# Idle memsets on the GpSimd queue between the row gathers, with a scratch buffer for them

A Trainium2 kernel in raw Bass, reviewed for correctness before it was run.

## The reference

~~~python
import numpy as np
import jax
import jax.numpy as jnp
def _softmax(x, axis=-1):
    return jax.nn.softmax(x, axis=axis)
def _gelu(x):
    return jax.nn.gelu(x, approximate=True)
def _silu(x):
    return jax.nn.silu(x)
def _sigmoid(x):
    return jax.nn.sigmoid(x)
def _layernorm(x, axis=-1, eps=1e-05):
    m = jnp.mean(x, axis=axis, keepdims=True)
    v = jnp.var(x, axis=axis, keepdims=True)
    return (x - m) / jnp.sqrt(v + eps)
def _scatter_add(tgt, idx, src, axis=0):
    return tgt.at[idx].add(src)
def _segment_sum(src, seg, n):
    return jax.ops.segment_sum(src, seg, n)
kernel_name = 'mk_gnn_resnorm_d1_gnn_r8_827ac8'
def setup_inputs(seed: int=0):
    np.random.seed(seed)
    _w = jnp.asarray
    def _rec_inputs():
        import jax
        import jax.numpy as jnp
        _gk = jax.random.key(seed)
        x = -0.000202 + 1 * jax.random.normal(jax.random.fold_in(_gk, 1), (12500, 64), jnp.float32)
        src = jax.random.randint(jax.random.fold_in(_gk, 2), (200000,), 0, 12500, jnp.int32)
        dst = jnp.minimum((12500 * jax.random.uniform(jax.random.fold_in(_gk, 3), (200000,)) ** 2.0).astype(jnp.int32), 99999)
        _o = jnp.argsort(dst, stable=True)
        src = src[_o]
        dst = dst[_o]
        edge_attr_41 = -0.000138925 + 0.999911 * jax.random.normal(jax.random.fold_in(_gk, 12), (200000, 41), jnp.float32)
        return (x, src, dst, edge_attr_41)
    x, src, dst, edge_attr_41 = _rec_inputs()
    def _L0_gnn_setup():
        import jax, jax.numpy as jnp
        import numpy as np
        N_NODES = 12500
        N_EDGES = 150000
        NODE_F = 64
        EDGE_F = 41
        EPS = 1e-05
        def _bn(x, gamma, beta):
            m = x.mean(axis=0)
            v = x.var(axis=0)
            return gamma * (x - m) * jax.lax.rsqrt(v + EPS) + beta
        key = jax.random.key(seed)
        ks = jax.random.split(key, 12)
        cat = 2 * NODE_F + EDGE_F
        return {'node_feats': jax.random.normal(ks[0], (N_NODES, NODE_F), dtype=jnp.float32), 'edge_feats': jax.random.normal(ks[1], (N_EDGES, EDGE_F), dtype=jnp.float32), 'src': jax.random.randint(ks[2], (N_EDGES,), 0, N_NODES, dtype=jnp.int32), 'dst': jax.random.randint(ks[3], (N_EDGES,), 0, N_NODES, dtype=jnp.int32), 'W1': jax.random.normal(ks[4], (NODE_F, cat), dtype=jnp.float32) / np.sqrt(cat), 'b1': jnp.zeros((NODE_F,), dtype=jnp.float32), 'W2': jax.random.normal(ks[5], (NODE_F, cat), dtype=jnp.float32) / np.sqrt(cat), 'b2': jnp.zeros((NODE_F,), dtype=jnp.float32), 'g1': jnp.ones((NODE_F,), dtype=jnp.float32), 'bt1': jnp.zeros((NODE_F,), dtype=jnp.float32), 'g2': jnp.ones((NODE_F,), dtype=jnp.float32), 'bt2': jnp.zeros((NODE_F,), dtype=jnp.float32), 'g3': jnp.ones((NODE_F,), dtype=jnp.float32), 'bt3': jnp.zeros((NODE_F,), dtype=jnp.float32)}
    _L0_gnn_all = _L0_gnn_setup()
    _L0_gnn_in = {k: v for k, v in _L0_gnn_all.items() if k in ('W1', 'b1', 'W2', 'b2', 'g1', 'bt1', 'g2', 'bt2', 'g3', 'bt3')}
    del _L0_gnn_all
    return {'x': x, 'src': src, 'dst': dst, 'edge_attr_41': edge_attr_41, 'L0_gnn_W1': _L0_gnn_in['W1'], 'L0_gnn_b1': _L0_gnn_in['b1'], 'L0_gnn_W2': _L0_gnn_in['W2'], 'L0_gnn_b2': _L0_gnn_in['b2'], 'L0_gnn_g1': _L0_gnn_in['g1'], 'L0_gnn_bt1': _L0_gnn_in['bt1'], 'L0_gnn_g2': _L0_gnn_in['g2'], 'L0_gnn_bt2': _L0_gnn_in['bt2'], 'L0_gnn_g3': _L0_gnn_in['g3'], 'L0_gnn_bt3': _L0_gnn_in['bt3']}
def reference(x, src, dst, edge_attr_41, L0_gnn_W1, L0_gnn_b1, L0_gnn_W2, L0_gnn_b2, L0_gnn_g1, L0_gnn_bt1, L0_gnn_g2, L0_gnn_bt2, L0_gnn_g3, L0_gnn_bt3):
    import jax
    import jax.numpy as jnp
    def _L0_gnn_ref(node_feats, edge_feats, src, dst, W1, b1, W2, b2, g1, bt1, g2, bt2, g3, bt3):
        import jax, jax.numpy as jnp
        import numpy as np
        N_NODES = 12500
        N_EDGES = 150000
        NODE_F = 64
        EDGE_F = 41
        EPS = 1e-05
        def _bn(x, gamma, beta):
            m = x.mean(axis=0)
            v = x.var(axis=0)
            return gamma * (x - m) * jax.lax.rsqrt(v + EPS) + beta
        total_edge = jnp.concatenate([node_feats[src], node_feats[dst], edge_feats], axis=-1)
        nbr_filter = jax.nn.sigmoid(_bn(total_edge @ W1.T + b1, g1, bt1))
        nbr_core = jax.nn.softplus(_bn(nbr_filter, g2, bt2))
        h = nbr_filter * nbr_core
        agg = jax.ops.segment_sum(h, dst, num_segments=N_NODES)
        new_node = _bn(agg, g3, bt3)
        return node_feats + new_node
    x = _layernorm(x + _L0_gnn_ref(x, edge_attr_41, src, dst, L0_gnn_W1, L0_gnn_b1, L0_gnn_W2, L0_gnn_b2, L0_gnn_g1, L0_gnn_bt1, L0_gnn_g2, L0_gnn_bt2, L0_gnn_g3, L0_gnn_bt3), axis=-1)
    return x
_drawn_inputs = setup_inputs
def setup_inputs(seed=0):
    import zlib
    import numpy as np
    out = dict(_drawn_inputs(seed))
    spreads = {'L0_gnn_b1': (0.0, 2.0),
     'L0_gnn_b2': (0.0, 0.1),
     'L0_gnn_g1': (1.0, 0.6),
     'L0_gnn_bt1': (0.0, 0.8),
     'L0_gnn_g2': (1.0, 0.6),
     'L0_gnn_bt2': (0.0, 2.0),
     'L0_gnn_g3': (1.0, 0.2),
     'L0_gnn_bt3': (0.0, 0.1)}
    factors = {}
    for name, (base, spread) in spreads.items():
        noise = np.random.default_rng([zlib.crc32(name.encode()), seed]).standard_normal(out[name].shape)
        drawn = base * np.exp(spread * noise) if base else spread * noise
        out[name] = jnp.asarray(drawn.astype(out[name].dtype))
    for name, factor in factors.items():
        out[name] = (out[name] * factor).astype(out[name].dtype)
    return out
~~~

## The kernel before

This version passed the check below.

Parts that the change does not touch are left out, as marked.

~~~python
import numpy as np
import concourse.bass as bass
from concourse import mybir
from contextlib import ExitStack
F32 = mybir.dt.float32
I32 = mybir.dt.int32
ALU = mybir.AluOpType
ACT = mybir.ActivationFunctionType
AX = mybir.AxisListType
N_NODES, N_EDGES, F, EDGE_F = 12500, 200000, 64, 41
EPS = 1e-5
P = 128
HALF = 512
TILES = HALF // P
GROUPS = N_EDGES // (2 * HALF)
CHUNK = 3
CHUNKS = GROUPS // CHUNK
T_HALF = (N_EDGES - GROUPS * 2 * HALF) // 2
T_P = 80
T_TILES = T_HALF // T_P
HALVES = 2 * GROUPS + 2
PAIRS_OF = (GROUPS + 1) // 2
MAIN = GROUPS * 2 * HALF
NODE_TILES = -(-N_NODES // P)
N_PAD = NODE_TILES * P
WIN = 84
WINDOWS = -(-N_NODES // WIN)
PAIRS = 7
BLOCKS = NODE_TILES // (2 * PAIRS)
PARTS_OF_BLOCK = [slice(b, min(b + 2, PAIRS)) for b in range(0, PAIRS, 2)]
B_PARTS = len(PARTS_OF_BLOCK)
E_ROWS = 42
Q_ROWS = 76
D_ROWS, D_HALVES = 78, 5
EXP_CAP = 1e18
PLAIN_MAX = 40.0
class Halves:
    def __init__(self, half, tile):
        self.half, self.tile, self.tiles = half, tile, half // tile
FULL, RAGGED = Halves(HALF, P), Halves(T_HALF, T_P)
def after(eng, sem, count):
    if isinstance(count, int) and count <= 0:
        return
    eng.wait_ge(sem, count)
def rounds(eng, total, slots, body):
    for s in range(slots):
        body(s, s, 0)
    turns = total // slots
    with eng.Fori(1, turns) as i:
        for s in range(slots):
            body(i * slots + s, s, i)
    for s in range(total - turns * slots):
        body(turns * slots + s, s, turns)
class Item:
    def __init__(self, c, slot, turn):
        self.c, self.slot, self.turn = c, slot, turn
        ragged = isinstance(c, int) and c == CHUNKS
        self.size, self.groups = (RAGGED, 1) if ragged else (FULL, CHUNK)
    def cols(self, buf):
        return buf[:] if self.size is FULL else buf[:, 0, 0:self.size.half]
def pipeline(eng, slots, lag, body):
    def step(t, s, turn):
        def back(k):
            c = t - k
            if isinstance(c, int) and not 0 <= c <= CHUNKS:
                return None
            return Item(c, (s - k) % slots, turn + (s - k) // slots)
        body(back)
    turns = CHUNKS // slots
    for t in range(3 * slots):
        step(t, t % slots, t // slots)
    with eng.Fori(3, turns) as i:
        for s in range(slots):
            step(i * slots + s, s, i)
    for t in range(turns * slots, CHUNKS + 1 + lag):
        step(t, t % slots, t // slots)
def build(nc, xt, x_nodes, src_t, src_r, dst_t, dst_r, dst_h, dst_hr, e_main,
          x, w_dst, w_src, w_edges, norms, out):
    ctx = ExitStack()
    with ctx:
        def dram(name, shape, dt=F32):
            return nc.dram_tensor(name, shape, dt, kind="Internal").ap()
        q_table = dram("q_table", [N_PAD, F])
        p_table = dram("p_table", [N_PAD, F])
        dst_f = dram("dst_f", [1, N_EDGES])
        base_f = dram("base_f", [1, HALVES])
        base_i = dram("base_i", [1, HALVES], I32)
        reach = dram("reach", [1, HALVES])
        edge_mem = dram("edge_mem", [GROUPS, P, HALF])
        near_mem = dram("near_mem", [GROUPS, P, TILES * WIN])
        edge_mem_r = dram("edge_mem_r", [P, T_HALF])
        def keep(name, shape, dt=F32):
            return ctx.enter_context(nc.sbuf_tensor(name, shape, dt))
        def sem(name):
            return ctx.enter_context(nc.semaphore(name))
        def chunk_of(c):
            return edge_mem[bass.ds(c * CHUNK, CHUNK)].rearrange("k p w -> p k w")
        ident = keep("ident", [P, P])
        fold = keep("fold", [P, P])
        base_s = keep("base_s", [1, HALVES], I32)
        base_c = keep("base_c", [1, CHUNKS + 1, 8], I32)
        flag = keep("flag", [1, 1], I32)
        beyond = keep("beyond", [1, 1])
        flag3 = keep("flag3", [1, 1], I32)
        rel = keep("rel", [P, GROUPS, 2 * TILES])
        rel_r = keep("rel_r", [T_P, 2 * T_TILES])
        dst_tf = keep("dst_tf", [P, GROUPS, 2 * TILES])
        dst_rf = keep("dst_rf", [T_P, 2 * T_TILES])
        iota_row = keep("iota_row", [P, WIN])
        gb = keep("gb", [P, 6])
        bn1 = keep("bn1", [P, 2])
        bn2 = keep("bn2", [P, 2])
        bn3 = keep("bn3", [P, 2])
        tmp = keep("tmp", [P, 12])
        bumps = sem("bumps")
        agg = keep("agg", [P, N_PAD])
        C_SLOTS = 12
        chunks = ctx.enter_context(ExitStack())
        s_all = chunks.enter_context(nc.sbuf_tensor("s_all", [P, C_SLOTS, CHUNK, HALF], F32))
        s_in = [s_all[:, s] for s in range(C_SLOTS)]
        READY_RUNS, GATE_RUNS = (range(18, 24), range(36, 42), range(54, 58)), (
            range(12, 18), range(24, 30), range(30, 36), range(42, 48), range(48, 54), range(58, 64), range(64, CHUNKS + 1))
        READY = [c for run in READY_RUNS for c in run]
        GATED = [c for run in GATE_RUNS for c in run]
        EARLY = 8
        MORE = len(READY) - EARLY
        early = [agg[:, n * CHUNK * HALF:(n + 1) * CHUNK * HALF].rearrange("p (k w) -> p k w", k=CHUNK) for n in range(EARLY)]
        stage = ExitStack()
        with stage:
            def sb(name, shape, dt=F32):
                return stage.enter_context(nc.sbuf_tensor(name, shape, dt))
            S = 4
            src_idx = sb("src_idx", [P, GROUPS, 2 * TILES], I32)
            src_idx_r = sb("src_idx_r", [T_P, 2 * T_TILES], I32)
            rows = [sb(f"rows{s}", [P, TILES, 2, F]) for s in range(S)]
            into_pair = [sb(f"into_z{s}", [P, 2, 2, HALF]) for s in range(2)]
            into_z = [into_pair[s // 2][:, s % 2] for s in range(S)]
            with_w = [sb(f"with_w{s}", [P, 2, F]) for s in range(S)]
            hot = [into_pair[s // 2][0:WIN, s % 2] for s in range(S)]
            e_in = [into_pair[s][WIN:WIN + E_ROWS] for s in range(2)]
            q_in = [with_w[s][0:Q_ROWS] for s in range(S)]
            d_in = sb("d_in", [WIN, 2, 2, HALF])
            near_pair = [sb(f"near_one{s}", [P, 2, TILES, WIN]) for s in range(2)]
            base_all = sb("base_all", [P, HALVES])
            z_pair = [sb(f"z_sb{s}", [P, 2, HALF]) for s in range(2)]
            z_sb = [z_pair[s // 2][:, s % 2] for s in range(S)]
            with_w_all = sb("with_w_all", [P, F])
            qw_in = with_w_all[0:WIN]
            w_both = sb("w_both", [P, 2, P])
            w_q, w_rows = w_both[:, 0], w_both[:, 1]
            stats = sb("stats", [P, GROUPS + 1, 6])
            x_in = [agg[:, n * PAIRS * P:(n + 1) * PAIRS * P].rearrange("p (b w) -> p b w", b=PAIRS) for n in range(BLOCKS)]
            in_sums, in_slots = agg[:, BLOCKS * PAIRS * P:], s_all[:, 7:].rearrange("p s k w -> p (s k w)")
            wide = PAIRS * 2 * P
            both_out = [(in_sums if n < 3 else in_slots)[:, n % 3 * wide:(n % 3 + 1) * wide] if n < 6 else in_slots[:, 3 * wide:4 * wide] for n in range(BLOCKS)]
            both_out = [block.rearrange("p (b k w) -> p b k w", b=PAIRS, k=2) for block in both_out]
            dst_hi = s_all[0:D_ROWS, 0:2].rearrange("p s k w -> p (s k) w")[:, 0:D_HALVES].bitcast(I32)
            dst_hf = s_all[0:D_ROWS, 2:4].rearrange("p s k w -> p (s k) w")[:, 0:D_HALVES]
            n_places = GROUPS * 2 * TILES
            dst_ti = s_all[:, 4:6].rearrange("p s k w -> p (s k w)")[:, 0:n_places].bitcast(I32).rearrange("p (g j) -> p g j", g=GROUPS)
            more = s_all[:, 4:7].rearrange("p s k w -> p (s k w)")
            dst_tri = more[0:T_P, n_places:n_places + 2 * T_TILES].bitcast(I32)
            beside = [more[:, at:at + HALF] for at in range(n_places + 8, n_places + 8 + 5 * HALF, HALF)]
            rows_ahead = [slot.rearrange("p (t h f) -> p t h f", t=TILES, h=2) for slot in beside[0:S]]
            X_GROUPS = 2 * S
            xg = [s_all[:, g // CHUNK, g % CHUNK] for g in range(6)] + [s_all[:, 3, 2], beside[S]]
            TURN_AFTER_BLOCK = {1: (0,), 2: (1,), 3: (2,), 4: (3,), 6: (4, 5)}
            TURN_BEFORE_Z = {0: 6, 2: 7, 4: 8, 5: 9, 6: 10, 7: 11, 9: 12, 10: 13, 11: 14, 13: 15, 14: 16, 16: 17, 17: 18}
            TURNED_BEFORE = 1 + max(TURN_BEFORE_Z.values())
            dst_ri = sb("dst_ri", [2, 1, T_HALF], I32)
            dst_rrf = sb("dst_rrf", [2, 1, T_HALF])
            low = sb("low", [D_ROWS, 3, D_HALVES])
            low_r = sb("low_r", [2, 3, 1])
            low_i = sb("low_i", [D_ROWS, D_HALVES], I32)
            low_ri = sb("low_ri", [2, 1], I32)
            reach_row = sb("reach_row", [1, HALVES])
            farthest = sb("farthest", [1, 1])
            iota_p = sb("iota_p", [P, 1])
            win_col = sb("win_col", [P, WINDOWS])
            z_ps = [stage.enter_context(nc.psum_tensor(f"z_ps{s}", [P, HALF], F32)) for s in range(2)]
            xg_ps = [stage.enter_context(nc.psum_tensor(f"xg_ps{s}", [P, HALF], F32)) for s in range(3)]
            node_ps = stage.enter_context(nc.psum_tensor("node_ps", [P, HALF], F32))
            node_col = node_ps[:, 0:HALVES]
            q_ps = [stage.enter_context(nc.psum_tensor(f"q_ps{s}", [P, 4, 2 * F], F32)) for s in range(2)]
            both_ps = [bank.rearrange("p (b k w) -> p b k w", b=2, k=2) for bank in
                       (q_ps[0][:].rearrange("p b w -> p (b w)"), q_ps[1][:].rearrange("p b w -> p (b w)"), z_ps[0][:], z_ps[1][:])]
            xg_ps.append(q_ps[0][:].rearrange("p b w -> p (b w)"))
            pair = q_ps[0][:, 0, :]
            iota_ps = node_ps[:, HALVES:HALVES + WIN]
            tiles_in, tiles_cast, places_made, iota_set, near_made = (
                sem(n) for n in ("tiles_in", "tiles_cast", "places_made", "iota_set", "near_made"))
            near_stored = [sem(f"near_stored{s}") for s in range(2)]
            src_in, dst_in, w_in, w_in2 = sem("src_in"), sem("dst_in"), sem("w_in"), sem("w_in2")
            x_loaded = [sem(f"x_loaded{n}") for n in range(BLOCKS)]
            q_stored = sem("q_stored")
            projected, v_copied = sem("projected"), sem("v_copied")
            p_copied, p_stored, ones_set = sem("p_copied"), sem("p_stored"), sem("ones_set1")
            dst_cast, lows, bases_out, bases_in, flag_set = (sem(n) for n in ("dst_cast", "lows", "bases_out", "bases_in", "flag_set"))
            made, masks, prep = sem("made"), sem("masks"), sem("prep")
            loaded = [sem(f"loaded{s}") for s in range(2)]
            d_loaded = sem("d_loaded")
            q_low, q_high = ([sem(f"{n}{s}") for s in range(S)] for n in ("q_low", "q_high"))
            gathered = [sem(f"gathered{s}") for s in range(S)]
            ahead = [sem(f"ahead{s}") for s in range(S)]
            z_stored = [sem(f"z_stored{s}") for s in range(2)]
            turned, xg_ready, hot_ready = (
                sem(n) for n in ("turned", "xg_ready", "hot_ready"))
            z_copied, z_counted = sem("z_copied"), sem("z_counted")
            e_ready, e_copied = sem("e_ready"), sem("e_copied")
            z_ahead = sem("z_ahead")
            win_loaded, win_hot, win_used = sem("win_loaded"), sem("win_hot"), sem("win_used")
            aggr, paired, rooted, bn1_steps = sem("aggr"), sem("paired"), sem("rooted"), sem("bn1_steps")
            R_SLOT, R_TURN = GROUPS % S, GROUPS // S
            FETCH_AT = (GROUPS // S * S - 32) // 2
            COUNTED = GROUPS // S * S - S
            summary = stats[:, COUNTED - 1, 3:6]
            late_stats = stats[:].rearrange("p g k -> p (g k)")[:, COUNTED * 6 - 3:]
            summed_up = sem("summed_up")
            def is_ahead(g):
                return isinstance(g, int) and S <= g < 2 * S
            blk = stage.enter_context(nc.Block())
            @blk.sync
            def _(sp):
                sp.dma_start(src_idx[:], src_t).then_inc(src_in, 16)
                sp.dma_start(dst_hi, dst_h).then_inc(dst_in, 16)
                sp.dma_start(dst_ri[:], dst_hr).then_inc(dst_in, 16)
                sp.dma_start(w_q, w_dst).then_inc(w_in, 16)
                for n in range(BLOCKS):
                    sp.dma_start(x_in[n], xt[n]).then_inc(x_loaded[n], 16)
                sp.dma_start(dst_ti, dst_t).then_inc(tiles_in, 16)
                sp.dma_start(dst_tri, dst_r).then_inc(tiles_in, 16)
                sp.wait_ge(dst_cast, 2)
                sp.dma_start(dst_f[:, 0:MAIN].rearrange("a (p w) -> (a p) w", p=D_ROWS),
                             dst_hf.rearrange("p h w -> p (h w)")).then_inc(bases_out, 16)
                sp.dma_start(dst_f[:, MAIN:].rearrange("a (p w) -> (a p) w", p=2), dst_rrf[:, 0, :]).then_inc(bases_out, 16)
                sp.wait_ge(lows, 1)
                for row, main, ragged in ((base_f, low[:, 0, :], low_r[:, 0, :]), (base_i, low_i[:], low_ri[:]),
                                          (reach, low[:, 2, :], low_r[:, 2, :])):
                    sp.dma_start(row[:, 0:2 * GROUPS].rearrange("a (p h) -> (a p) h", p=D_ROWS), main).then_inc(bases_out, 16)
                    sp.dma_start(row[:, 2 * GROUPS:].rearrange("a (p h) -> (a p) h", p=2), ragged).then_inc(bases_out, 16)
                sp.wait_ge(bases_out, 8 * 16)
                sp.dma_start(base_s[:], base_i).then_inc(bases_in, 16)
                sp.dma_start(reach_row[:], reach).then_inc(bases_in, 16)
                sp.dma_start(base_all[:], base_f.rearrange("a h -> (a h)").partition_broadcast(P)).then_inc(bases_in, 16)
                def fetch_ahead(n):
                    c = READY[n] if n < EARLY else GATED[n - EARLY]
                    last = ((c + 1) * CHUNK - 1) // 2
                    for s in range(2):
                        sp.wait_ge(z_stored[s], 16 * ((last - s) // 2 + 1))
                    sp.dma_start(early[n] if n < EARLY else s_in[n - EARLY], chunk_of(c)).then_inc(z_ahead, 16)
                def store_near(j, s):
                    sp.wait_ge(near_made, j + 1)
                    sp.dma_start(near_mem[bass.ds(j * 2, 2)].rearrange("k p w -> p k w"),
                                 near_pair[s][:].rearrange("p k t n -> p k (t n)")).then_inc(near_stored[s], 16)
                def spread_dst(j):
                    after(sp, hot_ready, j * 2)
                    if isinstance(j, int) and j == PAIRS_OF - 1:
                        sp.dma_start(d_in[:, 0], dst_f[:, j * 4 * HALF:MAIN].rearrange("a (h w) -> a h w", h=2).partition_broadcast(WIN)
                                     ).then_inc(d_loaded, 16)
                        sp.dma_start(d_in[:, 1, :, 0:T_HALF], dst_f[:, MAIN:].rearrange("a (h w) -> a h w", h=2).partition_broadcast(WIN)
                                     ).then_inc(d_loaded, 16)
                    else:
                        sp.dma_start(d_in[:].rearrange("p q h w -> p (q h w)"), dst_f[:, bass.ds(j * 4 * HALF, 4 * HALF)].partition_broadcast(WIN)
                                     ).then_inc(d_loaded, 16)
                def four_bases(i):
                    _, bases = nc.values_load_multi_w_load_instructions(
                        base_s[:, bass.ds(i * 2 * S, 2 * S)], engines=[mybir.EngineType.SP], min_val=0, max_val=N_PAD - WIN,
                        skip_runtime_bounds_check_because="the bases are clipped to this range where they are made")
                    return bases
                def load(j, s, bases, general):
                    if isinstance(j, int) and FETCH_AT <= j and 2 * (j - FETCH_AT) < EARLY + C_SLOTS:
                        fetch_ahead(2 * (j - FETCH_AT))
                        fetch_ahead(2 * (j - FETCH_AT) + 1)
                    spread_dst(j)
                    if not isinstance(j, int) or j >= 2:
                        store_near(j - 2, s)
                        sp.wait_ge(e_copied, j * 2 - 2)
                    elif j == 0:
                        sp.wait_ge(ones_set, 2)
                    sp.dma_start(e_in[s], e_main[bass.ds(j, 1)].rearrange("a r q h w -> (a r) q h w")).then_inc(loaded[s], 16)
                    if not general:
                        for q in range(2):
                            sp.dma_start(q_in[2 * s + q][:, 0, :], q_table[bass.ds(bases[4 * s + 2 * q], Q_ROWS), :]).then_inc(q_low[2 * s + q], 16)
                    if general:
                        for q in range(2):
                            with sp.Fori(0, WINDOWS) as w:
                                sp.wait_ge(win_used, (j * 2 + q) * WINDOWS + w + 1)
                                sp.dma_start(qw_in[:], q_table[bass.ds(w * WIN, WIN), :]).then_inc(win_loaded, 16)
                def all_groups(general):
                    if general:
                        for j in range(2):
                            load(j, j, None, True)
                        with sp.Fori(1, FETCH_AT // 2) as i:
                            for s in range(2):
                                load(i * 2 + s, s, None, True)
                        for j in range(FETCH_AT, PAIRS_OF):
                            load(j, j % 2, None, True)
                    else:
                        for j in range(PAIRS_OF):
                            if j % 2 == 0:
                                bases = four_bases(j // 2)
                            load(j, j % 2, bases, False)
                    store_near(PAIRS_OF - 2, PAIRS_OF % 2)
                    sp.wait_ge(near_made, PAIRS_OF)
                    sp.dma_start(near_mem[GROUPS - 1], near_pair[(PAIRS_OF - 1) % 2][:, 0].rearrange("p t n -> p (t n)")
                                 ).then_inc(near_stored[(PAIRS_OF - 1) % 2], 16)
                    for s in range(2):
                        sp.wait_ge(near_stored[s], 16 * ((PAIRS_OF - s + 1) // 2))
                    sp.wait_ge(z_ahead, 16 * (EARLY + C_SLOTS))
                sp.wait_ge(q_stored, 16 * BLOCKS)
                sp.wait_ge(flag_set, 1)
                spread = sp.value_load(flag[:], min_val=0, max_val=1)
                with sp.If(spread < 1):
                    all_groups(False)
                with sp.Else():
                    all_groups(True)
                sp.nop()
            @blk.gpsimd
            def _(gp):
                def gather(g, size, table):
                    s = g % S
                    if g >= 2 * S:
                        gp.wait_ge(turned, g - (2 * S if g < 3 * S else S) + 1)
                    to, done = (rows_ahead[s], ahead[s]) if is_ahead(g) else (rows[s], gathered[s])
                    lists = src_idx[:, g, :] if size is FULL else src_idx_r[:]
                    for t in range(size.tiles):
                        for h in range(2):
                            place = h * size.tiles + t
                            which = lists[:, place:place + 1]
                            gp.indirect_dma_start(out=to[0:size.tile, t, h, :], out_offset=None, in_=table,
                                                  in_offset=bass.IndirectOffsetOnAxis(ap=which, axis=0)).then_inc(done, 16)
                for t in (ident, fold):
                    gp.memset(t[:], 0.0).then_inc(masks, 1)
                gp.iota(iota_row[:], [[1, WIN]], base=0, channel_multiplier=0, allow_small_or_imprecise_dtypes=True).then_inc(made, 1)
                gp.iota(iota_p[:], [[0, 1]], base=0, channel_multiplier=1, allow_small_or_imprecise_dtypes=True).then_inc(made, 1)
                gp.iota(win_col[:], [[WIN, WINDOWS]], base=0, channel_multiplier=1, allow_small_or_imprecise_dtypes=True).then_inc(made, 1)
                for n, (t, off) in enumerate(((ident, 0), (fold, 0), (fold, -F), (fold, F))):
                    gp.wait_ge(masks, 2 + n)
                    gp.affine_select(out=t[:], in_=t[:], compare_op=ALU.not_equal, fill=1.0, base=off,
                                     pattern=[[-1, P]], channel_multiplier=1).then_inc(masks, 1)
                gp.wait_ge(src_in, 16)
                for g in range(X_GROUPS):
                    gather(g, FULL, x)
                gp.wait_ge(p_stored, 16 * BLOCKS)
                for g in range(X_GROUPS, GROUPS):
                    gather(g, FULL, p_table)
                gp.wait_ge(w_in2, (4 + S) * 16)
                gather(GROUPS, RAGGED, p_table)
            @blk.tensor
            def _(pe):
                def turn_x(g):
                    if g < S:
                        pe.wait_ge(gathered[g], 2 * TILES * 16)
                    else:
                        pe.wait_ge(ahead[g - S], 2 * TILES * 16)
                    if g == 0:
                        pe.wait_ge(masks, 6)
                    after(pe, xg_ready, g - 2)
                    for t in range(TILES):
                        mm = pe.transpose(xg_ps[g % 3][:, t * P:(t + 1) * P],
                                          (rows_ahead if g >= S else rows)[g % S][:, t, :, :].rearrange("p h f -> p (h f)"), ident[:])
                    mm.then_inc(turned, 1)
                def turn(g, s, turns, size):
                    lists = turns - (0 if isinstance(g, int) and g < S else 1)
                    pe.wait_ge(gathered[s], lists * 2 * TILES * 16 + 2 * size.tiles * 16)
                    if isinstance(g, int) and g < X_GROUPS + S:
                        pe.wait_ge(xg_ready, X_GROUPS)
                    else:
                        pe.wait_ge(z_copied, g - S + 1)
                    for t in range(size.tiles):
                        mm = pe.transpose(xg_ps[s][:, t * size.tile:(t + 1) * size.tile],
                                          rows[s][0:size.tile, t, :, :].rearrange("p h f -> p (h f)"), ident[0:size.tile, 0:size.tile])
                    mm.then_inc(turned, 1)
                pe.wait_ge(w_in, 16)
                pe.wait_ge(w_in2, (4 + S) * 16)
                for n in range(BLOCKS):
                    pe.wait_ge(x_loaded[n], 16)
                    for i, part in enumerate(PARTS_OF_BLOCK):
                        after(pe, v_copied if i % 2 else p_copied, (n - 1) * 2 + i // 2 + 1)
                        for b in range(part.start, part.stop):
                            mm = pe.matmul(both_ps[i][:, b - part.start], x_in[n][:, b, :], w_both[:], start=True, stop=True)
                        mm.then_inc(projected, 1)
                    for g in TURN_AFTER_BLOCK.get(n, ()):
                        turn_x(g)
                pe.wait_ge(v_copied, 2 * BLOCKS)
                pe.wait_ge(p_copied, 2 * BLOCKS)
                pe.wait_ge(made, 3)
                pe.wait_ge(masks, 6)
                def window(to, s, w, which, height, first, last):
                    for h in range(2):
                        mm = pe.matmul(to[h * F:(h + 1) * F, 0:w], which(h)[0:height], into_z[s][0:height, h, 0:w], start=first, stop=last)
                    return mm
                def z_of(g, s, turns, size, general):
                    w = size.half
                    to = z_ps[s % 2]
                    alone = not (isinstance(g, int) and g < X_GROUPS)
                    after(pe, e_copied, g - 1)
                    if s % 2 == 0:
                        pe.wait_ge(loaded[s // 2], 16 * turns + 16)
                    if not general:
                        pe.wait_ge(q_low[s], 16 * turns + 16)
                        pe.wait_ge(q_high[s], 16 * turns + 16)
                        pe.wait_ge(hot_ready, g + 1)
                        window(to, s, w, lambda h: with_w[s][:, h, :], P, True, alone).then_inc(e_ready if alone else win_used, 1)
                    else:
                        pe.wait_ge(win_loaded, (g * WINDOWS + 1) * 16)
                        pe.wait_ge(win_hot, g * WINDOWS + 1)
                        window(to, s, w, lambda h: with_w_all, P, True, False).then_inc(win_used, 1)
                        with pe.Fori(1, WINDOWS - 1) as k:
                            pe.wait_ge(win_loaded, (g * WINDOWS + k + 1) * 16)
                            pe.wait_ge(win_hot, g * WINDOWS + k + 1)
                            window(to, s, w, lambda h: with_w_all, WIN, False, False).then_inc(win_used, 1)
                        pe.wait_ge(win_loaded, (g + 1) * WINDOWS * 16)
                        pe.wait_ge(win_hot, (g + 1) * WINDOWS)
                        window(to, s, w, lambda h: with_w_all, WIN, False, alone).then_inc(win_used, 1)
                        pe.wait_ge(win_used, (g + 1) * WINDOWS + 1)
                        if alone:
                            pe.sem_inc(e_ready, 1)
                    if not alone:
                        pe.wait_ge(xg_ready, g + 1)
                        pe.matmul(to[:, 0:w], w_rows, xg[g][:, 0:w], start=False, stop=True).then_inc(e_ready, 1)
                def all_groups(general):
                    if general:
                        for g in range(X_GROUPS):
                            if TURN_BEFORE_Z.get(g, X_GROUPS) < X_GROUPS:
                                turn_x(TURN_BEFORE_Z[g])
                            z_of(g, g % S, g // S, FULL, True)
                        with pe.Fori(2, R_TURN) as i:
                            for s in range(S):
                                z_of(i * S + s, s, i, FULL, True)
                                turn(i * S + s, s, i, FULL)
                        for g in range(R_TURN * S, GROUPS):
                            z_of(g, g % S, R_TURN, FULL, True)
                            turn(g, g % S, R_TURN, FULL)
                    else:
                        for g in range(GROUPS):
                            soon = TURN_BEFORE_Z.get(g)
                            if soon is not None and soon < X_GROUPS:
                                turn_x(soon)
                            elif soon is not None:
                                turn(soon, soon % S, soon // S, FULL)
                            z_of(g, g % S, g // S, FULL, False)
                            if g >= TURNED_BEFORE:
                                turn(g, g % S, g // S, FULL)
                    z_of(GROUPS, R_SLOT, R_TURN, RAGGED, general)
                    turn(GROUPS, R_SLOT, R_TURN, RAGGED)
                    pe.wait_ge(z_copied, GROUPS + 1)
                    pair_sums(pe, fold, tmp, pair, aggr, paired)
                pe.wait_ge(flag_set, 1)
                spread = pe.value_load(flag[:], min_val=0, max_val=1)
                with pe.If(spread < 1):
                    all_groups(False)
                with pe.Else():
                    pe.sem_inc(win_used, 1)
                    all_groups(True)
            @blk.scalar
            def _(act):
                act.dma_start(w_rows, w_src).then_inc(w_in2, 16)
                act.dma_start(src_idx_r[:], src_r).then_inc(w_in2, 16)
                act.dma_start(gb[:], norms).then_inc(w_in2, 16)
                for s in range(S):
                    act.dma_start(with_w[s][Q_ROWS:], w_edges).then_inc(w_in2, 16)
                act.dma_start(with_w_all[WIN:], w_edges[WIN - Q_ROWS:, 0, :]).then_inc(w_in2, 16)
                def copy_x(g):
                    act.wait_ge(turned, g + 1)
                    if g == 0:
                        act.wait_ge(dst_cast, 2)
                    act.activation(xg[g], xg_ps[g % 3][:], ACT.Copy).then_inc(xg_ready, 1)
                q_view, p_view = (table.rearrange("(p n b h) f -> n p b (h f)", p=P, b=PAIRS, h=2) for table in (q_table, p_table))
                for n in range(BLOCKS):
                    for i in (0, 2):
                        part = PARTS_OF_BLOCK[i]
                        act.wait_ge(projected, n * B_PARTS + i + 1)
                        act.activation(both_out[n][:, part], both_ps[i][:, 0:part.stop - part.start], ACT.Copy).then_inc(p_copied, 1)
                    act.wait_ge(v_copied, 2 * n + 2)
                    act.wait_ge(p_copied, 2 * n + 2)
                    act.dma_start(q_view[n], both_out[n][:, :, 0]).then_inc(q_stored, 16)
                    act.dma_start(p_view[n], both_out[n][:, :, 1]).then_inc(p_stored, 16)
                    for g in TURN_AFTER_BLOCK.get(n, ()):
                        copy_x(g)
                def copy_z(g, s, turn, size):
                    act.wait_ge(e_ready, g + 1)
                    after(act, z_counted, g - S + 1)
                    if s % 2 == 0:
                        after(act, z_stored[s // 2], 16 * turn)
                    act.activation(z_sb[s][:, 0:size.half], z_ps[s % 2][:, 0:size.half], ACT.Copy).then_inc(e_copied, 1)
                def store_pair(j, s):
# ... lines 488 to 655 left out
        with stage:
            def sb(name, shape, dt=F32):
                return stage.enter_context(nc.sbuf_tensor(name, shape, dt))
# ... lines 659 to 663 left out
            S, FIRST = C_SLOTS, EARLY + MORE
            stats = sb("stats2", [P, GROUPS + 1, 6])
            pair_ps = stage.enter_context(nc.psum_tensor("pair_ps", [P, 512], F32))
# ... lines 667 to 673 left out
            MAIN_CHUNKS = CHUNKS - S - FIRST
# ... lines 675 to 767 left out
        with stage:
            def sb(name, shape, dt=F32):
                return stage.enter_context(nc.sbuf_tensor(name, shape, dt))
            H = 6
# ... lines 772 to 780 left out
            turn_ps = [stage.enter_context(nc.psum_tensor(f"turn_ps{s}", [P, CHUNK, TILES, P], F32)) for s in range(2)]
            sum_ps = stage.enter_context(nc.psum_tensor("sum_ps", [P, 512], F32))
            iota_bank = stage.enter_context(nc.psum_tensor("iota_ps", [P, 512], F32))
# ... lines 784 to 991 left out
        with stage:
            def sb(name, shape, dt=F32):
                return stage.enter_context(nc.sbuf_tensor(name, shape, dt))
            S, V = 4, 3
            N_HALF = N_NODES // 2
            COLS = 500
            PARTS = [slice(c, min(c + COLS, N_HALF)) for c in range(0, N_HALF, COLS)]
            N = len(PARTS)
# ... lines 1000 to 1010 left out
            APART = 2
# ... lines 1012 to 1015 left out
            y_ps = [stage.enter_context(nc.psum_tensor(f"y_ps{s}", [P, 512], F32)) for s in range(S)]
            var_ps = [stage.enter_context(nc.psum_tensor(f"var_ps{s}", [P, 512], F32)) for s in range(V)]
            pair_ps = stage.enter_context(nc.psum_tensor("pair_ps4", [P, 512], F32))
# ... lines 1019 to 1178 left out
def kernel(**inputs):
# ... lines 1180 to 1219 left out
    args = [nc.dram_tensor(k, v.shape, mybir.dt.from_np(v.dtype), kind="ExternalInput").ap() for k, v in arrays.items()]
    out = nc.dram_tensor("out", (P, N_NODES // 2), F32, kind="ExternalOutput").ap()
# ... lines 1222 to 1225 left out
~~~

## The change

The GpSimd queue issues eight indirect row gathers per group, almost back to back. The change adds a 5 KiB per partition scratch tile, `pace`, and clears it after every full group's gathers. Each clear occupies GpSimd for about a microsecond, so the gathers spread out in time and the loads and stores of the other queues can interleave with them on the shared DMA engines. No data that reaches the output passes through the new tile.

~~~diff
--- before.py
+++ after.py
@@ -175,8 +175,9 @@
             low_ri = sb("low_ri", [2, 1], I32)
             reach_row = sb("reach_row", [1, HALVES])
             farthest = sb("farthest", [1, 1])
             iota_p = sb("iota_p", [P, 1])
+            pace = sb("pace", [P, 1280])
             win_col = sb("win_col", [P, WINDOWS])
             z_ps = [stage.enter_context(nc.psum_tensor(f"z_ps{s}", [P, HALF], F32)) for s in range(2)]
             xg_ps = [stage.enter_context(nc.psum_tensor(f"xg_ps{s}", [P, HALF], F32)) for s in range(3)]
             node_ps = stage.enter_context(nc.psum_tensor("node_ps", [P, HALF], F32))
@@ -340,11 +341,13 @@
                                      pattern=[[-1, P]], channel_multiplier=1).then_inc(masks, 1)
                 gp.wait_ge(src_in, 16)
                 for g in range(X_GROUPS):
                     gather(g, FULL, x)
+                    gp.memset(pace[:], 0.0)
                 gp.wait_ge(p_stored, 16 * BLOCKS)
                 for g in range(X_GROUPS, GROUPS):
                     gather(g, FULL, p_table)
+                    gp.memset(pace[:], 0.0)
                 gp.wait_ge(w_in2, (4 + S) * 16)
                 gather(GROUPS, RAGGED, p_table)
             @blk.tensor
             def _(pe):
~~~

## The check

The check is the build for the chip, then a run in the instruction-level simulator with its race detector on. The run must end, and the outputs must be finite and agree with the reference within bounds. The ways it can end:

A. it passes
B. a data race: two accesses to the same memory (SBUF, PSUM or DRAM) that nothing orders, a PSUM bank conflict among them
C. a semaphore race: a wait that different increments can meet, or an increment or clear that is not ordered with a wait and can change what the wait sees
D. deadlock or hang: instructions wait on each other for ever, whether the build finds the cycle, the simulator stops, or the run times out
E. NaN or inf turns up in an output or on the way
F. wrong values: finite, but they differ from the reference by more than the check allows
G. a read of memory that was never written or still holds another tile's data, or an access out of bounds
H. the build refuses the kernel: no space, an operand or instruction that the hardware rules do not allow, or a check of the builder such as low-precision accumulation
I. the chip stops the program with an error

## The review, before the run

**SBUF space (the tightest number).** `pace` is [128, 1280] fp32, 5120 bytes per partition.

- Lasting tensors come to about 141,560 bytes. The large ones are `agg` 50,176, `s_all` 73,728, `rel` and `dst_tf` 6,240 each, `base_c` 2,112 and `base_s` 1,568.
- The first stage held about 65,740 bytes. The large ones are `into_pair` 16,384, `rows` 8,192, `d_in` 8,192, `z_pair` 8,192, `src_idx` 6,240, `near_pair` 5,376 and `stats` 4,704.
- That was about 207,300 bytes, and `pace` makes it about 212,420.
- The Trainium skill's SBUF page gives about 208 KiB usable, which is 212,992 bytes.
- Rounding every tensor up to 32 bytes gives about 212,800, still just under. Rounding to 64 bytes would go over.

It fits under the likely rule, with almost nothing left. A coarser alignment or hidden constants would make the build refuse it. The size looks chosen for the space that was left. Later stages do not allocate `pace`, because `sb` enters it on the first `stage`.

**Races on `pace`.** Only GpSimd writes it and nobody reads it. The 195 memsets (8 in the `X_GROUPS` loop, 187 in the next) carry no semaphore, so consecutive ones are write after write on one engine. Each Q7 core owns the same 16 partitions in every memset and takes its instructions in order, so no core touches bytes that another core wrote. The same-engine hazard on the GPSIMD page of the Trainium skill is a read of another core's partitions, and no read exists here. The value is always 0.0. The existing `gp.wait_ge(masks, 2 + n)` covers `affine_select`, which does read what was written before it. A detector that demands a semaphore even for same-engine write after write would object, and that is the main doubt about races.

**Reuse of the bytes after the stage.** `pace` sits about 65 KB into the stage area, and later stages may reuse that address. The last memset precedes `gp.wait_ge(w_in2, (4 + S) * 16)` and the ragged gathers. The tensor engine waits for those gathers through `gathered[s]`, and the stage's `nc.Block()` then closes. The memset has no completion increment of its own, so the ordering rests on the block's end draining GpSimd. Other tensors of the stage already depend on that boundary.

**Gather buffers.** `rows` is still protected by `gp.wait_ge(turned, ...)`, and program order on the queue is unchanged. The memset touches neither `src_idx` nor `rows`. The DMA descriptor rings lie in the separate carveout.

**Semaphore counts.** The memsets increment nothing.
- Each full group still adds 8 × 16 to `gathered[s]` or `ahead[s]`, and the ragged group adds 4 × 16.
- The waits `lists * 2 * TILES * 16 + 2 * size.tiles * 16` and `2 * TILES * 16` still match.
- `p_stored` at `16 * BLOCKS` and `w_in2` at `(4 + S) * 16` are untouched.

**Deadlock.** A memset waits for nothing, so no edge is added to any wait cycle. The gathers only issue later. At one element per cycle a memset takes about 1.07 µs, so 195 of them add at most about 0.2 ms. That is no threat to a run limit.

**Timing-dependent reuse.** Later gathers delay `turned`, `z_copied` and everything downstream. The reuse of `s_all` by `fetch_ahead` waits on `z_stored`, which follows the same chain, so slower gathers cannot let it overtake.

**Legality.** A GpSimd fp32 memset on 128 SBUF partitions is the form already used for `ident` and `fold`. It touches no PSUM. Contention with VectorE for the shared port costs time only.

**Numerics and uninitialised reads.** `pace` feeds nothing, so the values are those of the version that passed.

Least trusted: the allocation `pace = sb("pace", [P, 1280])`, with almost nothing to spare, and next the unsignalled repeated writes to it.

Chances: A 66%, B 14%, C 1%, D 1%, E 0.5%, F 1%, G 1%, H 15%, I 0.5%.

Forecast: A.

## The result

The version failed with a data race.

~~~text
RaceCondition: Single-core race (core 0)
WRITE(pace) without proper synchronization with prior op WRITE(pace) which is Pool instruction #23, but this WRITE is only synchronized with Pool instructions through #13.
Prior Instruction I-3623 :  PL Memset out=[dt.float32@pace_set:[[1280, 128], [1, 1280]]] mode=Const constant=0 
Current Instruction I-3648 :  PL Memset out=[dt.float32@pace_set:[[1280, 128], [1, 1280]]] mode=Const constant=0 
~~~

## The repair

A later version passed the same check. Against the failing version:

~~~diff
--- before.py
+++ after.py
@@ -171,18 +171,19 @@
             dst_rrf = sb("dst_rrf", [2, 1, T_HALF])
             low = sb("low", [D_ROWS, 3, D_HALVES])
             low_r = sb("low_r", [2, 3, 1])
             low_i = sb("low_i", [D_ROWS, D_HALVES], I32)
             low_ri = sb("low_ri", [2, 1], I32)
             reach_row = sb("reach_row", [1, HALVES])
             farthest = sb("farthest", [1, 1])
             iota_p = sb("iota_p", [P, 1])
             pace = sb("pace", [P, 1280])
+            paced = sem("paced")
             win_col = sb("win_col", [P, WINDOWS])
             z_ps = [stage.enter_context(nc.psum_tensor(f"z_ps{s}", [P, HALF], F32)) for s in range(2)]
             xg_ps = [stage.enter_context(nc.psum_tensor(f"xg_ps{s}", [P, HALF], F32)) for s in range(3)]
             node_ps = stage.enter_context(nc.psum_tensor("node_ps", [P, HALF], F32))
             node_col = node_ps[:, 0:HALVES]
             q_ps = [stage.enter_context(nc.psum_tensor(f"q_ps{s}", [P, 4, 2 * F], F32)) for s in range(2)]
             both_ps = [bank.rearrange("p (b k w) -> p b k w", b=2, k=2) for bank in
                        (q_ps[0][:].rearrange("p b w -> p (b w)"), q_ps[1][:].rearrange("p b w -> p (b w)"), z_ps[0][:], z_ps[1][:])]
             xg_ps.append(q_ps[0][:].rearrange("p b w -> p (b w)"))
@@ -336,23 +337,25 @@
                 gp.iota(iota_p[:], [[0, 1]], base=0, channel_multiplier=1, allow_small_or_imprecise_dtypes=True).then_inc(made, 1)
                 gp.iota(win_col[:], [[WIN, WINDOWS]], base=0, channel_multiplier=1, allow_small_or_imprecise_dtypes=True).then_inc(made, 1)
                 for n, (t, off) in enumerate(((ident, 0), (fold, 0), (fold, -F), (fold, F))):
                     gp.wait_ge(masks, 2 + n)
                     gp.affine_select(out=t[:], in_=t[:], compare_op=ALU.not_equal, fill=1.0, base=off,
                                      pattern=[[-1, P]], channel_multiplier=1).then_inc(masks, 1)
                 gp.wait_ge(src_in, 16)
                 for g in range(X_GROUPS):
                     gather(g, FULL, x)
-                    gp.memset(pace[:], 0.0)
+                    gp.memset(pace[:], 0.0).then_inc(paced, 1)
+                    gp.wait_ge(paced, g + 1)
                 gp.wait_ge(p_stored, 16 * BLOCKS)
                 for g in range(X_GROUPS, GROUPS):
                     gather(g, FULL, p_table)
-                    gp.memset(pace[:], 0.0)
+                    gp.memset(pace[:], 0.0).then_inc(paced, 1)
+                    gp.wait_ge(paced, g + 1)
                 gp.wait_ge(w_in2, (4 + S) * 16)
                 gather(GROUPS, RAGGED, p_table)
             @blk.tensor
             def _(pe):
                 def turn_x(g):
                     if g < S:
                         pe.wait_ge(gathered[g], 2 * TILES * 16)
                     else:
                         pe.wait_ge(ahead[g - S], 2 * TILES * 16)
~~~

## Which parts matter

Each of these was run through the same check:

- only the part of the repair at lines 180 to 180 (from `win_col = sb("win_col", [P, WINDOWS])`) of the failing version: failed with a data race, as before
- the repair without its part at lines 345 to 345 (from `gp.memset(pace[:], 0.0)`) of the failing version: failed with a data race, as before
- the repair without its part at lines 349 to 349 (from `gp.memset(pace[:], 0.0)`) of the failing version: failed with a data race, as before

## Why

**The fault.** Two loops of the GpSimd block issue `gp.memset(pace[:], 0.0)` after every full group: 8 trips over `X_GROUPS`, then 187 up to `GROUPS` = 195. Each one overwrites the same 1280 words on 128 partitions. None has a `then_inc`, so no wait is on a memset's own completion.

The check did not count these two GpSimd writes of the same bytes as ordered without a completion wait. Being on one engine's queue was not enough here. The message says this: both parties are `PL Memset` on `pace_set`, and the later one is "only synchronized with Pool instructions through #13" while the earlier is "#23".

**Where the numbers point.** Take the message's #13 as the third select, the last instruction that the `masks` waits cover, and count each gather but no wait:
- 2 memsets and 3 iotas come before the selects.
- Of the 4 `affine_select`, the third is #13 and the fourth #14.
- `gp.wait_ge(src_in, 16)` comes next and takes no number on that counting.
- The 8 gathers of `g` = 0 are #15 to #22.
- The first memset of `pace` is #23.

On that counting the prior write is trip 0. The ids I-3623 and I-3648 differ by 25, which is 8 × 3 + 1. That fits the memset of the next trip if each gather takes three ids; this is an inference.

Between those two memsets the GpSimd queue has no wait at all, because `gather` waits on `turned` only from `g >= 2 * S`, which is 8. The block's last wait on its own work is `gp.wait_ge(masks, 2 + n)` in the `affine_select` chain, all before #14. That wait reaches 5, which covers the third select (#13 here).

The waits on `turned` in the second loop do not help either. At `g >= 12` the wait is for `g - S + 1`, so it covers transposes of groups up to `g - 4`. Their gathers were issued before the memset of `g - 1`.

**The repair.** Three parts matter:
- `paced = sem("paced")` declares the semaphore.
- In the first loop, `.then_inc(paced, 1)` with `gp.wait_ge(paced, g + 1)`.
- The same pair in the second loop.

After the memset of group `g`, exactly `g + 1` increments have been issued, since `g` runs 0 to 194 over both loops without a gap. Each wait can therefore be met only when that memset has finished, and it stands before the next one.

The runs of parts confirm that both loops need it. The declaration alone still races. Without the change in the first loop it races again. Without the change in the second loop it races too, so the waits on `turned` do not order those memsets.

With the first loop unrepaired, the second loop's first wait would ask for 9 after one increment. The race was reported before any such hang could show.

The repair orders the writes; it does not merely hide them from the check. It also holds the next group's gathers until the memset ends, a stronger pacing than before. No line of it is unrelated. Deleting the memsets and `pace` would remove the race as well (not run as a repair; that is the earlier version, which passed).

The evidence does not settle whether the end of the block would have ordered the last memset before later stages reuse those bytes. The check stopped earlier.

## On a chip

Probably only the checker objects: every write puts 0.0 into a tile nobody reads. The GPSIMD page of the Trainium skill says that each Q7 core keeps its own 16 partitions and starts the next instruction after finishing its share of the last, so overlapping memsets would leave the same zeros. Whether the last memset could run into a later stage's use of those bytes is not shown.

## The review in hindsight

The review named the true cause and then discounted it, giving B 14%. The step that went wrong is letting this settle the race question: "Each Q7 core owns the same 16 partitions in every memset and takes its instructions in order, so no core touches bytes that another core wrote." That is right, but it argues about the chip's result. The check includes a race detector, and nothing shown said that program order on one queue would satisfy it.

It also passed over a hint: "The existing `gp.wait_ge(masks, 2 + n)` covers `affine_select`, which does read what was written before it." That chain shows the passing kernel putting a completion wait between GpSimd instructions that write the same tile, `fold`, three times over, though `affine_select` also reads the tile, so the chain alone does not show that two plain writes need one. The memsets had neither increment nor wait, and `gather` has no wait for `g` below 8. So the code alone shows nothing ordering the first two writes. "Nobody reads it" was correct but did not close the question, because two writes are also a pair of accesses.

The checks of space, semaphore counts and deadlock hold up as far as the run reached: the build accepted the extra 5120 bytes.

## What to carry to other kernels

In a kernel with hand-written semaphores, a scratch tile that is only written can still need ordering between its writes: the race detector counted two memsets on the GpSimd queue as a race. When a compute instruction off TensorE is added inside a loop, check that a wait that covers its completion, or an explicit drain, stands before the next trip writes the same bytes. Do this in every loop that holds the instruction, since repairing one of two loops here left the race. Waits that cover other work, such as older gathers, do not count unless they cover the completion of the instruction in question.
